# A change to a kernel

A Trainium2 kernel in raw Bass. Each change is traced through the code before it is run; then its result is given, and at the end why.

## The inputs

The reference program's inputs, by name, type and shape:

~~~text
L0_attn_hidden_states: float32 [16, 512, 256]
L0_attn_mu0: float32 [256]
L0_attn_W_x0: float32 [160, 256]
L0_attn_W_x2: float32 [256, 160]
L0_attn_x_bias: float32 [5, 256]
L0_attn_W_r: float32 [128, 256]
L0_attn_W_w1: float32 [64, 256]
L0_attn_W_w2: float32 [128, 64]
L0_attn_b_w2: float32 [128]
L0_attn_W_k: float32 [128, 256]
L0_attn_W_v: float32 [256, 256]
L0_attn_W_g: float32 [256, 256]
L0_attn_bonus: float32 [4, 32]
L0_attn_gn_weight: float32 [256]
L0_attn_gn_bias: float32 [256]
L0_attn_W_o: float32 [256, 256]
L0_ffn_w1: float32 [1024, 256]
L0_ffn_b1: float32 [1024]
L0_ffn_w2: float32 [256, 1024]
L0_ffn_b2: float32 [256]
~~~

## The kernel

This version passes the check below. Parts that the changes do not touch are left out, as marked.

~~~python
from contextlib import ExitStack
import concourse.bass as bass
from concourse import mybir
ALU = mybir.AluOpType
ACT = mybir.ActivationFunctionType
AX_X = mybir.AxisListType.X
F32 = mybir.dt.float32
F16 = mybir.dt.float16
U8 = mybir.dt.uint8
P = 128
LN_EPS = 1e-5
GN_EPS = 1e-5
def rwkv6_gated_ffn(nc, x, mu0, wx0, wx2, x_bias, wr, ww1, ww2, b_w2, wk, wv, wg, bonus,
                    gn_w, gn_b, wo, w1_rows, w1_cols, b1, w2_rows, w2_cols, b2,
                    ident, level_masks, head_ones, out):
    B, T, HID = x.shape
    HB = HID // P
    C = T // P
    NH = head_ones.shape[1]
    DK = P // NH
    DV = wv.shape[2] // NH
    VD = NH * DV
    NMU = x_bias.shape[2]
    R = wx0.shape[2] // 8
    GLR = ww2.shape[0] // 2
    MT = w1_rows.shape[1]
    Q = P // 2
    L = Q.bit_length() - 1
    HALF = Q // 2
    NQ = T // Q
    CH = C * NH
    HC = C // 2
    HT = HC * P
    HG = HC * NH
    HP = NH // 2
    BANK = 512
    MW, MR, MK, MV, MG = 1, 0, 2, 3, 4
    ORDER = (MW, MR, MK, MV, MG)
    with ExitStack() as ctx:
        def sb(name, shape, dt):
            return ctx.enter_context(nc.sbuf_tensor(name, shape, dt))
        def sem(name):
            return ctx.enter_context(nc.semaphore(name))
        front_ps = ctx.enter_context(nc.psum_tensor("front_ps", [P, 2 * 512], F32))
        back_ps = ctx.enter_context(nc.psum_tensor("back_ps", [P, 2 * 512], F32))
        hid_ps = ctx.enter_context(nc.psum_tensor("hid_ps", [P, 2, T], F32))
        ffn_ps = ctx.enter_context(nc.psum_tensor("ffn_ps", [P, HB, T], F32))
        mu0_s = sb("mu0_s", [P, HB], F32)
# ... lines 49 to 72 left out
        sign1 = sb("sign1", [P, HB, MT * P], F16)
        sign2 = sb("sign2", [P, MT, HID], F16)
        ident_s = sb("ident_s", [P, P], F32)
        ident_q = sb("ident_q", [P, Q], F32)
        masks_s = sb("masks_s", [P, L, HALF], U8)
        ones_s = sb("ones_s", [P, NH], F32)
        xt = sb("xt", [P, C, HID], F32)
        stats = sb("stats", [P, C, 6], F32)
        meanvar = sb("meanvar", [P, C, 2], F32)
        var_eps = sb("var_eps", [P, C], F32)
        rstd = sb("rstd", [P, C], F32)
        minus_half = sb("minus_half", [P, CH], F32)
        xnT = sb("xnT", [P, HB, T + 1], F32)
        xh = sb("xh", [P, HB, T], F16)
        xl = sb("xl", [P, HB, T], F16)
        delta = sb("delta", [P, HB, T], F32)
        y0 = sb("y0", [P, HB, T], F32)
# ... lines 90 to 110 left out
        RK = sb("RK", [P, 2, T], F32)
        Dw = [dF] + [sb(f"D{l}", [P, T >> l], F32) for l in range(1, L + 1)]
        zd = sb("zd", [P, T], F32)
        p0 = sb("p0", [P, CH], F32)
        Rx = sb("Rx", [P, 2, NQ * NH * HALF], F32)
        PT = sb("PT", [P, CH, Q], F32)
        Kt = sb("Kt", [P, C, P], F32)
# ... lines 118 to 138 left out
        zeros_ready = sem("zeros_ready")
# ... lines 140 to 143 left out
        setup_dve = sem("setup_dve")
# ... lines 145 to 152 left out
        xnT_psum = sem("xnT_psum")
        xnT_ready = sem("xnT_ready")
        xh_ready = sem("xh_ready")
        xl_ready = sem("xl_ready")
        delta_ready = sem("delta_ready")
        y0_ready = sem("y0_ready")
# ... lines 159 to 169 left out
        mus_psum = sem("mus_psum")
        yt_ready = sem("yt_ready")
        y_ready = sem("y_ready")
# ... lines 173 to 197 left out
        zd_ready = sem("zd_ready")
        D_ready = sem("D_ready")
        diag_psum = sem("diag_psum")
        p0_ready = sem("p0_ready")
        diag_done = sem("diag_done")
        rx_ready = sem("rx_ready")
        lev_psum = sem("lev_psum")
# ... lines 205 to 214 left out
        o_psum = [sem(f"o_psum{b}") for b in range(2)]
# ... lines 216 to 230 left out
        def wait(eng, s, value):
            if not (isinstance(value, int) and value <= 0):
                eng.wait_ge(s, value)
        def blocks(ap, half, m):
            return ap.rearrange("p (b two m) -> p b two m", two=2, m=m)[:, :, half, :]
        def decay_of(l, half):
            m = 1 << l
            return Dw[l][:, :].rearrange("p (b two) -> p b two", two=2)[:, :, half:half + 1]\
                .to_broadcast([P, T // (2 * m), m])
        def rows(eng, body):
            body((1, 0, 0), None, None)
            body((2, 1, 1), (1, 0, 0), None)
            body((3, 2, 2), (2, 1, 1), (1, 0, 0))
            with eng.Fori(2, B - 1) as i:
                before = eng.snap(i - 1)
                here = eng.snap(i + 0)
                after = eng.snap(i + 1)
                last = eng.snap(i + 2)
                body((last, after, after), (after, here, here), (here, before, before))
            body(None, (B, B - 1, B - 1), (B - 1, B - 2, B - 2))
            body(None, None, (B, B - 1, B - 1))
        def held(eng, value):
            if not isinstance(value, int):
                eng.lower_val(value)
            return value
        def later(row):
            return None if row and isinstance(row[2], int) and row[2] == 0 else row
        def do(step, row, *args):
            if row:
                step(*row, *args)
        block = ctx.enter_context(nc.Block())
        @block.sync
        def _(sp):
            def load_x(n, p, i):
                wait(sp, xnT_psum, p)
                sp.dma_start(xt[:, :, :], x_tok[i]).then_inc(x_loaded, 16)
            def load_residual(n, p, j):
                wait(sp, stored, 16 * p)
                sp.dma_start(xres[:, :, :], x_tok[j]).then_inc(xres_loaded, 16)
            def stack(n, p, _):
                sp.wait_ge(xph_ready, n)
                wait(sp, mus_psum, NMU * p)
                for row, k in enumerate((MR, MK, MV, MG)):
                    for q in range(4):
                        if row == 0 and q == 2:
                            sp.wait_ge(xpl_ready, n)
                        part = (xph, xph, xpl, xpl)[q]
                        sp.dma_start(xps[R * q:R * q + R, k, :], part[R * row:R * row + R, :])\
                            .then_inc(xps_loaded[k], 16)
            def store(n, p, j):
                for b in range(2):
                    sp.wait_ge(out_ready[b], n)
                sp.dma_start(out_tok[j], xres[:, :, :]).then_inc(stored, 16)
            load_x(1, 0, 0)
            for dst, src in first_loads:
                sp.dma_start(dst[:], src).then_inc(first_loaded, 16)
            for dst, src in loads:
                sp.dma_start(dst if dst is masks_f else dst[:], src).then_inc(const_loaded, 16)
            def body(A, F, K):
                do(stack, F)
                do(load_x, later(A))
                do(load_residual, K)
                do(store, K)
            rows(sp, body)
            sp.wait_ge(stored, 16 * B)
        @block.scalar
        def _(act):
# ... lines 298 to 300 left out
            act.dma_start(w2_cols_s, w2_cols).then_inc(ffn_w_loaded, 16)
            front_halves = front_ps[:, :].rearrange("p (a t) -> p a t", a=HB)
            hid_halves = hid_ps[:, :, :]
            def x_out(n, p, _):
                act.wait_ge(xnT_psum, n)
                wait(act, y_ready, NMU * p)
                act.activation(xnT[:, :, 1:T + 1], hid_halves, ACT.Copy).then_inc(xnT_ready, 1)
            def x_high(n, p, _):
                act.wait_ge(xnT_psum, n)
                wait(act, hid_psum, MT * p)
                act.activation(xh[:, :, :], hid_halves, ACT.Copy).then_inc(xh_ready, 1)
            def gelu(n, p, _, m):
                if m == 0 and isinstance(p, int) and p == 0:
                    act.wait_ge(alphas_ready, 1)
                act.wait_ge(hid_psum, MT * p + m + 1)
                wait(act, ffn2_done, MT * p + max(m - 1, 0))
                wait(act, hl_ready, MT * p + max(m - 1, 0))
                for dst, done in ((hh, hh_ready), (hf, gelu_done)):
                    act.activation(dst[:, m % 2, :], hid_ps[:, m % 2, :], ACT.Gelu,
                                   bias=b1_s[:, m:m + 1], scale=alpha1[:, m:m + 1]).then_inc(done, 1)
# ... lines 321 to 333 left out
            def xpw_tanhs(n, p, _):
                act.wait_ge(xpw_psum, n)
                wait(act, mus_psum, NMU * (p - 1) + 1)
                act.activation(xps[:, MW, :], front_ps[:, 0:T], ACT.Tanh).then_inc(xpw_high, 1)
                wait(act, xpw_ready, p)
                act.activation(xpt[:, 0, :], front_ps[:, 0:T], ACT.Tanh).then_inc(xpw_tanh, 1)
            def xp_tanhs(n, p, _):
                act.wait_ge(xp_psum, n)
                for k in (MR, MK, MV, MG):
                    wait(act, xps_loaded[k], 64 * p)
                act.activation(xph[:, :], front_ps[:, T:2 * T], ACT.Tanh).then_inc(xph_ready, 1)
                wait(act, xpl_ready, p)
                act.activation(xpt[:, 1, :], front_ps[:, T:2 * T], ACT.Tanh).then_inc(xp_tanh, 1)
            def y0_high(n, p, _):
                act.wait_ge(y0_ready, n)
                wait(act, xp_psum, p)
                act.activation(y0h[:, :, :], y0[:, :, :], ACT.Copy).then_inc(y0h_ready, 1)
            def w_tanh(n, p, _):
                act.wait_ge(w1_psum, n)
                wait(act, w2_psum, p)
                act.activation(wst[:, :], front_ps[:, 0:T], ACT.Tanh).then_inc(wsth_ready, 1)
                wait(act, wst_ready, p)
                act.activation(wt[:, :], front_ps[:, 0:T], ACT.Tanh).then_inc(wt_ready, 1)
            def decay(n, p, _):
                act.wait_ge(w2_psum, n)
                act.activation(ew[:, :], front_ps[:, 0:T], ACT.Exp, bias=bw2_s[:, 0:1])\
                    .then_inc(ew_ready, 1)
                act.wait_ge(ew_ready, n)
                wait(act, r_upd, L * (p - 1) + 1)
                wait(act, k_upd, L * (p - 1) + 1)
                wait(act, D_ready, L * (p - 1) + 1)
                act.activation(dF[:, :], ew[:, :], ACT.Exp, scale=-1.0).then_inc(d_ready, 1)
            def r_out(n, p, _):
                act.wait_ge(r_psum, n)
                wait(act, zd_ready, p)
                act.activation(rkF[:, 0, :], front_ps[:, T:2 * T], ACT.Copy).then_inc(r_ready, 1)
            def k_out(n, p, _):
                act.wait_ge(k_psum, n)
                act.activation(rkF[:, 1, :], front_ps[:, 0:T], ACT.Copy).then_inc(k_ready, 1)
            def v_out(n, p, _):
                act.wait_ge(v_psum, n)
                wait(act, o_psum[1], p)
                act.activation(vf[:, :, :].rearrange("p a b -> p (a b)"), front_ps[:, :], ACT.Copy)\
                    .then_inc(v_ready, 1)
            def g_tanh(n, p, _):
                act.wait_ge(g_psum, n)
                wait(act, sg_ready, p)
                act.activation(tg[:, :, :], front_halves, ACT.Tanh, scale=0.5).then_inc(tg_ready, 1)
            def kt_out(n, p, _):
                act.wait_ge(kt_psum, n)
                wait(act, u_psum, p)
                act.activation(Kt[:, :, :].rearrange("p c k -> p (c k)"), back_ps[:, 0:C * P], ACT.Copy)\
                    .then_inc(kt_ready, 1)
            def o_square(n, p, _, b):
                act.wait_ge(o_psum[b], n)
                wait(act, oT_psum[b], p)
                act.activation(on[:, b * HG:(b + 1) * HG, :].rearrange("p a b -> p (a b)"),
                               back_ps[:, b * BANK:(b + 1) * BANK], ACT.Square).then_inc(osq_ready[b], 1)
            def o_affine(n, p, _, a):
                act.wait_ge(oT_psum[a], n)
                for m in range(HB):
                    wait(act, s_psum[m], p)
                act.activation(og[:, a, :], back_ps[:, a * BANK:(a + 1) * BANK], ACT.Identity,
                               bias=gnb_s[:, a:a + 1], scale=gnw_s[:, a:a + 1]).then_inc(oT_ready[a], 1)
            def z_out(n, p, _):
                act.wait_ge(ffn2_done, MT * n)
                wait(act, gate_ready, p)
                for a in range(HB):
                    last = act.activation(zh[:, a, :], ffn_ps[:, a, :], ACT.Identity,
                                          bias=b2_s[:, a:a + 1], scale=alpha2[:, a:a + 1])
                last.then_inc(zh_ready, 1)
            def z_tanh(n, p, _):
                act.wait_ge(zh_ready, n)
                for b in range(2):
                    wait(act, sgt_ready[b], p)
                act.activation(gate[:, :, :], zh[:, :, :], ACT.Tanh).then_inc(tz_ready, 1)
            x_out(1, 0, 0)
            x_high(1, 0, 0)
            y0_high(1, 0, 0)
            act.wait_ge(ffn_w_loaded, 64)
            act.activation(w1_rows_s, w1_rows_s, ACT.Abs).then_inc(abs_done, 1)
            act.activation(w2_rows_s, w2_rows_s, ACT.Abs).then_inc(abs_done, 1)
            act.activation(sign1[:, :, :].rearrange("p a b -> p (a b)"), w1_cols_s, ACT.Sign)
            act.activation(sign2[:, :, :].rearrange("p a b -> p (a b)"), w2_cols_s, ACT.Sign)\
                .then_inc(sign_done, 1)
            act.wait_ge(setup_dve, 1)
            act.wait_ge(setup_pool, 1)
            def body(A, F, K):
                do(expand, K, 5)
                do(gelu, F, 5)
                do(k_out, F)
                do(kt_out, K)
                do(gelu, F, 6)
                do(gelu, F, 7)
                do(o_square, K, 0)
                do(o_square, K, 1)
                do(v_out, F)
                do(x_out, later(A))
                do(x_high, later(A))
                do(expand, F, 0)
                do(o_affine, K, 1)
                do(o_affine, K, 0)
                do(g_tanh, F)
                do(y0_high, later(A))
                do(gelu, A, 0)
                do(gelu, A, 1)
                do(z_out, F)
                do(z_tanh, F)
                do(xp_tanhs, A)
                do(xpw_tanhs, A)
                do(gelu, A, 2)
                do(expand, F, 1)
                do(gelu, A, 3)
                do(expand, F, 2)
                do(expand, F, 3)
                do(w_tanh, A)
                do(gelu, A, 4)
                do(expand, F, 4)
                do(decay, A)
                do(r_out, A)
            rows(act, body)
        @block.gpsimd
        def _(pool):
            pool.memset(Sx[:, :, :, :], 0.0)
            pool.memset(xnT[:, :, 0:1], 0.0)
            pool.memset(minus_half[:, :], -0.5).then_inc(zeros_ready, 1)
            def k_step(n, p, _, l):
                m = 1 << l
                pool.wait_ge(lev_psum, L * p + l + 1)
                if l:
                    pool.wait_ge(k_upd, L * p + l)
                    pool.wait_ge(D_ready, L * p + l)
                else:
                    pool.wait_ge(rk_taken, n)
                    pool.wait_ge(d_ready, n)
                early = blocks(RK[:, 1, :], 0, m)
                pool.tensor_tensor(early, early, decay_of(l, 1), ALU.mult).then_inc(k_upd, 1)
            def h_low(n, p, _, m):
                pool.wait_ge(gelu_done, MT * p + m + 1)
                wait(pool, ffn2_done, MT * p + max(m - 1, 0))
                pool.tensor_tensor(hl[:, m % 2, :], hf[:, m % 2, :], hh[:, m % 2, :], ALU.subtract)\
                    .then_inc(hl_ready, 1)
            def mix_sum(n, p, _, o):
                pool.wait_ge(yt_ready, NMU * p + o + 1)
                used = (w1_psum, r_psum, k_psum, v_psum, g_psum)
                wait(pool, used[o - 2], n) if o >= 2 else wait(pool, used[4 - o], p)
                pool.tensor_tensor(yy[:, o % 2, :].rearrange("p (a t) -> p a t", a=HB),
                                   yt[:, o % 2, :].rearrange("p (a t) -> p a t", a=HB),
                                   xnT[:, :, 1:T + 1], ALU.add).then_inc(y_ready, 1)
            def ln_power(n, p, _):
                pool.wait_ge(ln_var, n)
                wait(pool, xn_ready, p)
                pool.tensor_tensor(rstd[:, :], var_eps[:, :], minus_half[:, 0:C], ALU.pow)\
                    .then_inc(ln_rstd, 1)
            def diagonal_in(n, p, _):
                pool.wait_ge(p0_ready, n)
                wait(pool, o_psum[1], p)
                pool.tensor_tensor(PT[:, :, :], ident_q[:, :].unsqueeze(1).to_broadcast([P, CH, Q]),
                                   p0[:, :].unsqueeze(2).to_broadcast([P, CH, Q]), ALU.mult)\
                    .then_inc(diag_done, 1)
            def x_low(n, p, _):
                pool.wait_ge(xnT_ready, n)
                pool.wait_ge(xh_ready, n)
                pool.tensor_tensor(xl[:, :, :], xnT[:, :, 1:T + 1], xh[:, :, :], ALU.subtract)\
                    .then_inc(xl_ready, 1)
            def o_power(n, p, _, b):
                half = slice(b * HG, (b + 1) * HG)
                pool.wait_ge(ss_eps_ready[b], n)
                wait(pool, on_ready[b], p)
                pool.tensor_tensor(rs[:, half], ss[:, half], minus_half[:, half], ALU.pow)\
                    .then_inc(rs_ready[b], 1)
            pool.wait_ge(zeros_ready, 1)
            ln_power(1, 0, 0)
            x_low(1, 0, 0)
            pool.wait_ge(sign_done, 1)
            pool.memset(Rx[:, :, :], 0.0).then_inc(setup_pool, 1)
            pool.wait_ge(setup_dve, 1)
            pool.wait_ge(alphas_ready, 1)
            def body(A, F, K):
                do(diagonal_in, K)
                do(k_step, K, 0)
                do(h_low, F, 2)
                do(k_step, K, 1)
                do(mix_sum, F, 0)
                do(mix_sum, F, 1)
                do(k_step, K, 2)
                do(h_low, F, 3)
                do(k_step, K, 3)
                do(h_low, F, 4)
                do(mix_sum, F, 2)
                do(ln_power, later(A))
                do(k_step, K, 4)
                do(k_step, K, 5)
                do(h_low, F, 5)
                do(mix_sum, F, 3)
                do(h_low, F, 6)
                do(mix_sum, F, 4)
                do(h_low, F, 7)
                do(o_power, K, 0)
                do(o_power, K, 1)
                do(x_low, later(A))
                do(h_low, A, 0)
                do(h_low, A, 1)
            rows(pool, body)
        @block.vector
        def _(dve):
            step = [0]
            def then(ins):
                step[0] += 1
                ins.then_inc(su, 1)
                dve.wait_ge(su, step[0])
            def ln_stats_step(n, p, _):
                dve.wait_ge(x_loaded, 16 * n)
                for c in range(C):
                    last = dve.bn_stats(stats[:, c, :], xt[:, c, :])
                last.then_inc(ln_stats, 1)
                dve.wait_ge(zeros_ready, 1)
                dve.wait_ge(ln_stats, n)
                for c in range(C):
                    last = dve.bn_aggr(meanvar[:, c, :], stats[:, c, :])
                last.then_inc(ln_aggr, 1)
                dve.wait_ge(ln_aggr, n)
                wait(dve, ln_rstd, p)
                dve.tensor_scalar(var_eps[:, :], meanvar[:, :, 1], LN_EPS, None, ALU.add)\
                    .then_inc(ln_var, 1)
            def ln_apply(n, p, _):
                dve.wait_ge(ln_rstd, n)
                for c in range(C):
                    last = dve.tensor_scalar(xt[:, c, :], xt[:, c, :], meanvar[:, c, 0:1],
                                             rstd[:, c:c + 1], ALU.subtract, ALU.mult)
                last.then_inc(xn_ready, 1)
            def shift(n, p, _):
                dve.wait_ge(xnT_ready, n)
                dve.tensor_tensor(delta[:, :, :], xnT[:, :, 0:T], xnT[:, :, 1:T + 1], ALU.subtract)\
                    .then_inc(delta_ready, 1)
            def first_mix(n, p, _):
                dve.wait_ge(delta_ready, n)
                for a in range(HB):
                    last = dve.scalar_tensor_tensor(y0[:, a, :], delta[:, a, :], mu0_s[:, a:a + 1],
                                                    xnT[:, a, 1:T + 1], ALU.mult, ALU.add)
                last.then_inc(y0_ready, 1)
            def y0_low(n, p, _):
                dve.wait_ge(y0h_ready, n)
                dve.wait_ge(y0_ready, n)
                wait(dve, xp_psum, p)
                dve.tensor_tensor(y0l[:, :, :], y0[:, :, :], y0h[:, :, :], ALU.subtract)\
                    .then_inc(y0l_ready, 1)
            def split_xpw(n, p, _):
                dve.wait_ge(xpw_tanh, n)
                dve.wait_ge(xpw_high, n)
                low = slice(2 * R, 4 * R)
                dve.tensor_tensor(xps[low, MW, :], xpt[low, 0, :], xps[low, MW, :], ALU.subtract)\
                    .then_inc(xpw_ready, 1)
            def split_xp(n, p, _):
                dve.wait_ge(xp_tanh, n)
                for k in (MR, MK, MV, MG):
                    wait(dve, xps_loaded[k], 64 * p)
                dve.wait_ge(xph_ready, n)
                dve.tensor_tensor(xpl[:, :], xpt[:, 1, :], xph[:, :], ALU.subtract)\
                    .then_inc(xpl_ready, 1)
            def mix(n, p, _, o):
                k = ORDER[o]
                dve.wait_ge(mus_psum, NMU * p + o + 1)
                wait(dve, y_ready, NMU * p + max(o - 1, 0))
                for a in range(HB):
                    last = dve.scalar_tensor_tensor(yt[:, o % 2, a * T:(a + 1) * T],
                                                    front_ps[:, a * T:(a + 1) * T], xb_s[:, a, k:k + 1],
                                                    delta[:, a, :], ALU.add, ALU.mult)
                last.then_inc(yt_ready, 1)
            def split_w(n, p, _):
                dve.wait_ge(wt_ready, n)
                dve.wait_ge(wsth_ready, n)
                dve.tensor_tensor(wst[GLR:P, :], wt[GLR:P, :], wst[GLR:P, :], ALU.subtract)\
                    .then_inc(wst_ready, 1)
            def g_silu(n, p, _):
                dve.wait_ge(tg_ready, n)
                for b in range(2):
                    wait(dve, og_ready[b], p)
                dve.scalar_tensor_tensor(sg[:, :, :], tg[:, :, :], 1.0,
                                         front_ps[:, :].rearrange("p (a t) -> p a t", a=HB),
                                         ALU.add, ALU.mult).then_inc(sg_ready, 1)
            def z_silu(n, p, _):
                dve.wait_ge(tz_ready, n)
                dve.scalar_tensor_tensor(gate[:, :, :], gate[:, :, :], 1.0, zh[:, :, :],
                                         ALU.add, ALU.mult).then_inc(gate_ready, 1)
            def take(n, p, _):
                dve.wait_ge(r_ready, n)
                dve.wait_ge(k_ready, n)
                wait(dve, o_psum[1], p)
                dve.tensor_copy(RK[:, :, :], rkF[:, :, :]).then_inc(rk_taken, 1)
            def bonus_in(n, p, _):
                dve.wait_ge(r_ready, n)
                dve.wait_ge(k_ready, n)
                wait(dve, diag_psum, p)
                dve.scalar_tensor_tensor(zd[:, :], rkF[:, 0, :], u_s[:, 0:1], rkF[:, 1, :],
                                         ALU.mult, ALU.mult).then_inc(zd_ready, 1)
            def decays(n, p, _, levels):
                for l in levels:
                    pair = Dw[l - 1][:, :].rearrange("p (b two) -> p b two", two=2)
                    if l > 1:
                        dve.wait_ge(D_ready, L * p + l - 1)
                    else:
                        dve.wait_ge(d_ready, n)
                        wait(dve, k_upd, L * p)
                    dve.tensor_tensor(Dw[l][:, :], pair[:, :, 0], pair[:, :, 1], ALU.mult)\
                        .then_inc(D_ready, 1)
            def diagonal_out(n, p, _):
                dve.wait_ge(diag_psum, n)
                wait(dve, diag_done, p)
                dve.tensor_copy(p0[:, :].rearrange("p (b g) -> p b g", b=2),
                                back_ps[:, :].rearrange("p (b x) -> p b x", b=2)[:, :, 0:CH // 2]).then_inc(p0_ready, 1)
            def select(n, p, _, l):
                m = 1 << l
                before = held(dve, L * p + l) if l else n
                made = held(dve, L * p + l + 1)
                dve.wait_ge(setup_dve, 1)
                dve.wait_ge(sel_done if l else diag_done, before)
                dve.wait_ge(lev_psum, made)
                dst = PT[:, :, :].rearrange("p g (b two m) -> p g b two m", two=2, m=m)[:, :, :, 1, :]
                src = back_ps[:, :].rearrange("p (g x) -> p g x", x=Q)[:, :, 0:HALF].rearrange("p g (b m) -> p g b m", m=m)
                msk = masks_s[:, l, :].rearrange("p (b m) -> p b m", m=m).unsqueeze(1)\
                    .to_broadcast([P, CH, HALF // m, m])
                dve.copy_predicated(dst, msk, src).then_inc(sel_done, 1)
            def r_step(n, p, _, l):
                m = 1 << l
                dve.wait_ge(rx_ready, L * p + l + 1)
                if l:
                    dve.wait_ge(D_ready, L * p + l)
                    dve.wait_ge(r_upd, L * p + l)
                else:
                    dve.wait_ge(rk_taken, n)
                    dve.wait_ge(d_ready, n)
                late = blocks(RK[:, 0, :], 1, m)
                dve.tensor_tensor(late, late, decay_of(l, 0), ALU.mult).then_inc(r_upd, 1)
            def states(n, p, _):
                dve.wait_ge(u_psum, n)
# ... lines 670 to 679 left out
            def spread(n, p, _):
                dve.wait_ge(st_ready, (NQ - 1) * n)
                wait(dve, o_psum[1], p)
                for h in range(NH):
                    q = slice(DK * h, DK * h + DK)
                    last = dve.tensor_copy(Sx[q, :, h % HP, :], St[q, :, :])
                last.then_inc(sx_ready, 1)
            def o_variance(n, p, _, b):
                half = slice(b * HG, (b + 1) * HG)
                dve.wait_ge(osq_ready[b], n)
                dve.tensor_reduce(ss[:, half], on[:, half, :], AX_X, ALU.add).then_inc(ss_ready[b], 1)
                dve.wait_ge(ss_ready[b], n)
                dve.tensor_scalar(ss[:, half], ss[:, half], DV * GN_EPS, None, ALU.add)\
                    .then_inc(ss_eps_ready[b], 1)
            def o_normalise(n, p, _, b):
                half = slice(b * HG, (b + 1) * HG)
                dve.wait_ge(rs_ready[b], n)
                dve.tensor_tensor(on[:, half, :],
                                  back_ps[:, b * BANK:(b + 1) * BANK].rearrange("p (g v) -> p g v", v=DV),
                                  rs[:, half].unsqueeze(2).to_broadcast([P, HG, DV]), ALU.mult)\
                    .then_inc(on_ready[b], 1)
            def o_gate(n, p, _, a):
                dve.wait_ge(oT_ready[a], n)
                dve.wait_ge(sg_ready, n)
                dve.tensor_tensor(og[:, a, :], og[:, a, :], sg[:, a, :], ALU.mult).then_inc(og_ready[a], 1)
            def s_gate(n, p, _, m):
                dve.wait_ge(s_psum[m], n)
                dve.wait_ge(gate_ready, n)
                wait(dve, outT_psum[m], p)
                dve.tensor_tensor(sgt[:, m, :], back_ps[:, m * BANK:(m + 1) * BANK], gate[:, m, :], ALU.mult)\
                    .then_inc(sgt_ready[m], 1)
            def residual(n, p, _, m):
                chan = slice(m * P, (m + 1) * P)
                dve.wait_ge(outT_psum[m], n)
                dve.wait_ge(xres_loaded, 16 * n)
                dve.tensor_tensor(xres[:, :, chan],
                                  back_ps[:, m * BANK:(m + 1) * BANK].rearrange("p (c h) -> p c h", c=C),
                                  xres[:, :, chan], ALU.add).then_inc(out_ready[m], 1)
            ln_stats_step(1, 0, 0)
            ln_apply(1, 0, 0)
            dve.wait_ge(first_loaded, 16 * len(first_loads))
            shift(1, 0, 0)
            first_mix(1, 0, 0)
            dve.wait_ge(const_loaded, 16 * len(loads))
            full_masks = masks_f.rearrange("p (l k) -> p l k", k=P // 2)
            for j in range(2):
                half = slice(j * Q, (j + 1) * Q)
# ... lines 727 to 742 left out
            dve.tensor_scalar(gnb_s[:, :], gnb_s[:, :], 0.5, None, ALU.mult)
            dve.tensor_scalar(b2_s[:, :], b2_s[:, :], 0.5, None, ALU.mult).then_inc(setup_dve, 1)
            y0_low(1, 0, 0)
            dve.wait_ge(abs_done, 2)
# ... lines 747 to 749 left out
            dve.tensor_scalar(alpha2[:, :], alpha2[:, :], 0.5 / (MT * P), None, ALU.mult)\
                .then_inc(alphas_ready, 1)
            dve.wait_ge(setup_dve, 1)
            dve.wait_ge(alphas_ready, 1)
            dve.wait_ge(setup_pool, 1)
            def body(A, F, K):
                do(mix, F, 0)
                do(r_step, K, 1)
                do(select, K, 0)
                do(mix, F, 1)
                do(r_step, K, 2)
                do(select, K, 1)
                do(r_step, K, 3)
                do(decays, K, range(4, 7))
                do(split_w, F)
                do(mix, F, 2)
                do(select, K, 2)
                do(r_step, K, 4)
                do(ln_stats_step, later(A))
                do(select, K, 3)
                do(mix, F, 3)
                do(r_step, K, 5)
                do(select, K, 4)
                do(select, K, 5)
                do(z_silu, K)
                do(mix, F, 4)
                do(states, K)
                do(spread, K)
                do(ln_apply, later(A))
                do(decays, F, range(1, 4))
                do(o_variance, K, 0)
                do(o_variance, K, 1)
                do(take, F)
                do(bonus_in, F)
                do(o_normalise, K, 1)
                do(o_normalise, K, 0)
                do(shift, later(A))
                do(first_mix, later(A))
                do(o_gate, K, 1)
                do(o_gate, K, 0)
                do(g_silu, F)
                do(y0_low, later(A))
                do(r_step, F, 0)
                do(s_gate, K, 1)
                do(s_gate, K, 0)
                do(residual, K, 1)
                do(residual, K, 0)
                do(split_xpw, A)
                do(split_xp, A)
                do(diagonal_out, F)
            rows(dve, body)
        @block.tensor
        def _(pe):
            def mm(dst, pairs, start=True, stop=True):
                for k, (a, b) in enumerate(pairs):
                    last = pe.matmul(dst, a, b, start=start and k == 0, stop=stop and k == len(pairs) - 1,
                                     skip_group_check=True)
                return last
            def x_transpose(n, p, _):
                pe.wait_ge(xn_ready, n)
                wait(pe, gelu_done, MT * p)
                for c in range(C):
                    for a in range(HB):
                        last = pe.transpose(hid_ps[:, a, c * P:(c + 1) * P],
                                            xt[:, c, a * P:(a + 1) * P], ident_s[:, :])
                last.then_inc(xnT_psum, 1)
            def mix_rank(n, p, _):
                pe.wait_ge(y0l_ready, n)
                wait(pe, sg_ready, p)
                for k, done in ((0, xpw_psum), (1, xp_psum)):
                    cols = slice(k * P, (k + 1) * P)
                    mm(front_ps[:, k * T:(k + 1) * T],
                       [(w[:, a, cols], y[:, a, :]) for a in range(HB)
                        for w, y in ((wx0_h, y0h), (wx0_l, y0h), (wx0_h, y0l))]).then_inc(done, 1)
            def ffn1(n, p, _, m):
                if m == 0:
                    pe.wait_ge(xh_ready, n)
                    pe.wait_ge(xl_ready, n)
                wait(pe, gelu_done, MT * p + max(m - 1, 0))
                mm(hid_ps[:, m % 2, :], [(sign1[:, a, m * P:(m + 1) * P], part[:, a, :])
                                         for a in range(HB) for part in (xh, xl)]).then_inc(hid_psum, 1)
            def ffn2(n, p, _, m):
                if m == 0:
                    wait(pe, zh_ready, p)
                pe.wait_ge(hl_ready, MT * p + m + 1)
                for a in range(HB):
                    last = mm(ffn_ps[:, a, :], [(sign2[:, m, a * P:(a + 1) * P], part[:, m % 2, :])
                                                for part in (hh, hl)], start=m == 0, stop=m == MT - 1)
                last.then_inc(ffn2_done, 1)
            def mus(n, p, _, o):
# ... lines 840 to 845 left out
                if o == 1:
                    pe.wait_ge(yt_ready, NMU * p + 1)
                if o == 2:
                    pe.wait_ge(wt_ready, n)
                    pe.wait_ge(yt_ready, NMU * p + 2)
                if o == 3:
                    pe.wait_ge(ew_ready, n)
# ... lines 853 to 855 left out
                for a in range(HB):
                    last = mm(front_ps[:, a * T:(a + 1) * T], [(wx2_s[:, k, a * P:(a + 1) * P], xps[:, k, :])])
                last.then_inc(mus_psum, 1)
            def project(dst, w, o):
                return mm(dst, [(w[:, a, :], yy[:, o % 2, a * T:(a + 1) * T]) for a in range(HB)])
            def w_rank(n, p, _):
                pe.wait_ge(yt_ready, NMU * p + 2)
                pe.wait_ge(y_ready, NMU * p + 1)
                project(front_ps[:, 0:T], ww1_s, 0).then_inc(w1_psum, 1)
            def w_proj(n, p, _):
                pe.wait_ge(yt_ready, NMU * p + 3)
                pe.wait_ge(wst_ready, n)
                mm(front_ps[:, 0:T], [(ww2_h[:, :], wst[:, :]), (ww2_l[:, :], wst[:, :])])\
                    .then_inc(w2_psum, 1)
            def r_proj(n, p, _):
                pe.wait_ge(y_ready, NMU * p + 2)
                project(front_ps[:, T:2 * T], wr_s, 1).then_inc(r_psum, 1)
            def k_proj(n, p, _):
                pe.wait_ge(yt_ready, NMU * p + 4)
                pe.wait_ge(y_ready, NMU * p + 3)
                project(front_ps[:, 0:T], wk_s, 2).then_inc(k_psum, 1)
            def v_proj(n, p, _):
                pe.wait_ge(yt_ready, NMU * p + 5)
                pe.wait_ge(y_ready, NMU * p + 4)
                for c in range(C):
                    last = mm(front_ps[:, c * VD:(c + 1) * VD],
                              [(yy[:, 1, a * T + c * P:a * T + (c + 1) * P], wv_s[:, a, :])
                               for a in range(HB)])
                last.then_inc(v_psum, 1)
            def g_proj(n, p, _):
                pe.wait_ge(v_ready, n)
                pe.wait_ge(y_ready, NMU * p + 5)
                for a in range(HB):
                    last = project(front_ps[:, a * T:(a + 1) * T], wg_s[:, :, a * P:(a + 1) * P], 4)
                last.then_inc(g_psum, 1)
            back_groups = back_ps[:, :].rearrange("p (g x) -> p g x", x=Q)
            def diagonal(n, p, _):
                pe.wait_ge(setup_dve, 1)
                pe.wait_ge(zd_ready, n)
                for b in range(2):
                    wait(pe, out_ready[b], p)
                for i in range(NQ):
                    c, j = i // 2, i % 2
                    for hp in range(2):
                        pair, col = slice(hp * Q, (hp + 1) * Q), hp * BANK + c * HP
                        last = mm(back_ps[j * Q:(j + 1) * Q, col:col + HP],
                                  [(zd[pair, i * Q:(i + 1) * Q], ones_s[pair, hp * HP:(hp + 1) * HP])])
                last.then_inc(diag_psum, 1)
            def level(n, p, _, l):
                expanded = held(pe, L * p + l + 1)
                done = held(pe, L * p + l)
                pe.wait_ge(setup_dve, 1)
                pe.wait_ge(rx_ready, expanded)
                if l:
                    pe.wait_ge(k_upd, done)
                    pe.wait_ge(sel_done, done)
                else:
                    pe.wait_ge(rk_taken, n)
                    pe.wait_ge(p0_ready, n)
                for i in range(NQ):
                    c, j = i // 2, i % 2
                    for hp in range(2):
# ... lines 918 to 922 left out
            def k_transpose(n, p, _):
                pe.wait_ge(k_upd, L * n)
                pe.wait_ge(sel_done, L * n)
                for c in range(C):
                    last = pe.transpose(back_ps[:, c * P:(c + 1) * P], RK[:, 1, c * P:(c + 1) * P],
                                        ident_s[:, :])
                last.then_inc(kt_psum, 1)
            def updates(n, p, _):
                taken = held(pe, L * n)
                pe.wait_ge(setup_dve, 1)
                pe.wait_ge(kt_ready, n)
                pe.wait_ge(v_ready, n)
                pe.wait_ge(sel_done, taken)
                for i in [*range(0, NQ - 1, 2), *range(1, NQ - 1, 2)]:
                    c, s = i // 2, slice((i % 2) * Q, (i % 2 + 1) * Q)
# ... lines 938 to 971 left out
            def o_transpose(n, p, _, a):
                pe.wait_ge(on_ready[a], n)
                onf = on[:, :, :].rearrange("p (a c h) v -> p a c (h v)", a=HB, c=C)
                for c in range(C):
                    last = pe.transpose(back_ps[:, a * BANK + c * P:a * BANK + (c + 1) * P],
                                        onf[:, a, c, :], ident_s[:, :])
                last.then_inc(oT_psum[a], 1)
            def o_proj(n, p, _, m):
                for a in range(HB):
                    pe.wait_ge(og_ready[a], n)
                mm(back_ps[:, m * BANK:(m + 1) * BANK],
                   [(wo_s[:, a, m * P:(m + 1) * P], og[:, a, :]) for a in range(HB)]).then_inc(s_psum[m], 1)
            def s_transpose(n, p, _, m):
                pe.wait_ge(sgt_ready[m], n)
                for c in range(C):
                    last = pe.transpose(back_ps[:, m * BANK + c * P:m * BANK + (c + 1) * P],
                                        sgt[:, m, c * P:(c + 1) * P], ident_s[:, :])
                last.then_inc(outT_psum[m], 1)
# ... lines 990 to 994 left out
            def body(A, F, K):
                do(r_proj, F)
                do(level, K, 4)
                do(mus, F, 3)
                do(ffn2, F, 4)
                do(level, K, 5)
                do(k_proj, F)
                do(k_transpose, K)
                do(mus, F, 4)
                do(updates, K)
                do(ffn2, F, 5)
                do(ffn1, F, 7)
                do(v_proj, F)
                do(attend_states, K)
                do(attend, K, 0)
                do(attend, K, 1)
                do(ffn2, F, 6)
                do(x_transpose, later(A))
                do(ffn2, F, 7)
                do(g_proj, F)
                do(o_transpose, K, 1)
                do(ffn1, A, 0)
                do(o_transpose, K, 0)
                do(ffn1, A, 1)
                do(o_proj, K, 1)
                do(o_proj, K, 0)
                do(mix_rank, A)
                do(s_transpose, K, 1)
                do(s_transpose, K, 0)
                do(ffn1, A, 2)
                do(ffn2, A, 0)
                do(diagonal, F)
                do(ffn1, A, 3)
                do(level, F, 0)
                do(mus, A, 0)
                do(ffn2, A, 1)
                do(level, F, 1)
                do(ffn2, A, 2)
                do(mus, A, 1)
                do(ffn1, A, 4)
                do(ffn1, A, 5)
                do(w_rank, A)
                do(level, F, 2)
                do(mus, A, 2)
                do(level, F, 3)
                do(ffn1, A, 6)
                do(w_proj, A)
                do(ffn2, A, 3)
            rows(pe, body)
def _layouts(np, a):
    P_ = 128
    T_, R_, NH_, L_ = 512, 32, 4, 7
    HID_ = a["L0_attn_W_r"].shape[1]
    def cols(v):
        return v.reshape(-1, P_).T
    def lhsT(w):
        return w.T.reshape(-1, P_, w.shape[0]).transpose(1, 0, 2)
# ... lines 1052 to 1057 left out
    return {
# ... lines 1059 to 1061 left out
        "wx2": np.tile(a["L0_attn_W_x2"].reshape(HID_, 5, R_).transpose(2, 1, 0), (4, 1, 1)),
        "x_bias": a["L0_attn_x_bias"].reshape(5, -1, P_).transpose(2, 1, 0),
        "wr": lhsT(a["L0_attn_W_r"]),
        "ww1": np.tile(lhsT(a["L0_attn_W_w1"]), (1, 1, 2)),
        "ww2": np.tile(a["L0_attn_W_w2"].T, (2, 1)),
# ... lines 1067 to 1084 left out
def kernel(**inputs):
# ... lines 1086 to 1092 left out
    for name, a in laid.items():
        feed[f"in_{name}"] = a
        args[name] = nc.dram_tensor(f"in_{name}", a.shape, mybir.dt.from_np(a.dtype), kind="ExternalInput").ap()
    y = nc.dram_tensor("out_y", laid["x"].shape, F32, kind="ExternalOutput").ap()
# ... lines 1097 to 1100 left out
~~~

## The check

Each version is built for the chip and then run in the instruction-level simulator with its race detector on. The run must end, and the outputs must be finite and agree with the reference within bounds. A version can fail by a data race, a semaphore race, a deadlock, NaN or inf, wrong values, a read of memory that it has not written, or a refusal by the build. The simulator fills memory that was never written with NaN and refuses most reads of bytes that still belong to an earlier tile. The race detector takes semaphore waits and drains, with what follows from them, as order. Queue order serves between TensorE's matmuls and transposes, except in the row-tile case below; on another engine it does not order a compute instruction's write after an earlier compute instruction's read, whatever the distance. It also counts as data races, when nothing orders them, two engines on one PSUM bank and 32-partition quadrant, reads included; two matmuls from different row tiles of one tiling mode into one bank and quadrant; and two Pool instructions in which different Q7 cores both read or both write the same 16 partitions, the cores being counted from each operand's start partition. A wait on an engine's compute instruction covers its earlier compute instructions. Most reads of SBUF or PSUM bytes last written under another tensor's name are refused, padding included.

## Change 1, to the kernel above

~~~diff
--- before.py
+++ after.py
@@ -73,7 +73,7 @@
         sign1 = sb("sign1", [P, HB, MT * P], F16)
         sign2 = sb("sign2", [P, MT, HID], F16)
         ident_s = sb("ident_s", [P, P], F32)
-        ident_q = sb("ident_q", [P, Q], F32)
+        ident_q = sb("ident_q", [P, Q], U8)
         masks_s = sb("masks_s", [P, L, HALF], U8)
         ones_s = sb("ones_s", [P, NH], F32)
         xt = sb("xt", [P, C, HID], F32)
@@ -82,7 +82,7 @@
         var_eps = sb("var_eps", [P, C], F32)
         rstd = sb("rstd", [P, C], F32)
         minus_half = sb("minus_half", [P, CH], F32)
-        xnT = sb("xnT", [P, HB, T + 1], F32)
+        xnT = sb("xnT", [P, HB, T], F32)
         xh = sb("xh", [P, HB, T], F16)
         xl = sb("xl", [P, HB, T], F16)
         delta = sb("delta", [P, HB, T], F32)
@@ -111,7 +111,6 @@
         RK = sb("RK", [P, 2, T], F32)
         Dw = [dF] + [sb(f"D{l}", [P, T >> l], F32) for l in range(1, L + 1)]
         zd = sb("zd", [P, T], F32)
-        p0 = sb("p0", [P, CH], F32)
         Rx = sb("Rx", [P, 2, NQ * NH * HALF], F32)
         PT = sb("PT", [P, CH, Q], F32)
         Kt = sb("Kt", [P, C, P], F32)
@@ -198,7 +197,6 @@
         zd_ready = sem("zd_ready")
         D_ready = sem("D_ready")
         diag_psum = sem("diag_psum")
-        p0_ready = sem("p0_ready")
         diag_done = sem("diag_done")
         rx_ready = sem("rx_ready")
         lev_psum = sem("lev_psum")
@@ -268,8 +266,10 @@
                 wait(sp, stored, 16 * p)
                 sp.dma_start(xres[:, :, :], x_tok[j]).then_inc(xres_loaded, 16)
             def stack(n, p, _):
+                held(sp, n)
+                used = held(sp, NMU * p)
+                wait(sp, mus_psum, used)
                 sp.wait_ge(xph_ready, n)
-                wait(sp, mus_psum, NMU * p)
                 for row, k in enumerate((MR, MK, MV, MG)):
                     for q in range(4):
                         if row == 0 and q == 2:
@@ -304,7 +304,7 @@
             def x_out(n, p, _):
                 act.wait_ge(xnT_psum, n)
                 wait(act, y_ready, NMU * p)
-                act.activation(xnT[:, :, 1:T + 1], hid_halves, ACT.Copy).then_inc(xnT_ready, 1)
+                act.activation(xnT[:, :, :], hid_halves, ACT.Copy).then_inc(xnT_ready, 1)
             def x_high(n, p, _):
                 act.wait_ge(xnT_psum, n)
                 wait(act, hid_psum, MT * p)
@@ -455,7 +455,7 @@
         @block.gpsimd
         def _(pool):
             pool.memset(Sx[:, :, :, :], 0.0)
-            pool.memset(xnT[:, :, 0:1], 0.0)
+            pool.memset(PT[:, :, :], 0.0)
             pool.memset(minus_half[:, :], -0.5).then_inc(zeros_ready, 1)
             def k_step(n, p, _, l):
                 m = 1 << l
@@ -479,23 +479,12 @@
                 wait(pool, used[o - 2], n) if o >= 2 else wait(pool, used[4 - o], p)
                 pool.tensor_tensor(yy[:, o % 2, :].rearrange("p (a t) -> p a t", a=HB),
                                    yt[:, o % 2, :].rearrange("p (a t) -> p a t", a=HB),
-                                   xnT[:, :, 1:T + 1], ALU.add).then_inc(y_ready, 1)
+                                   xnT[:, :, :], ALU.add).then_inc(y_ready, 1)
             def ln_power(n, p, _):
                 pool.wait_ge(ln_var, n)
                 wait(pool, xn_ready, p)
                 pool.tensor_tensor(rstd[:, :], var_eps[:, :], minus_half[:, 0:C], ALU.pow)\
                     .then_inc(ln_rstd, 1)
-            def diagonal_in(n, p, _):
-                pool.wait_ge(p0_ready, n)
-                wait(pool, o_psum[1], p)
-                pool.tensor_tensor(PT[:, :, :], ident_q[:, :].unsqueeze(1).to_broadcast([P, CH, Q]),
-                                   p0[:, :].unsqueeze(2).to_broadcast([P, CH, Q]), ALU.mult)\
-                    .then_inc(diag_done, 1)
-            def x_low(n, p, _):
-                pool.wait_ge(xnT_ready, n)
-                pool.wait_ge(xh_ready, n)
-                pool.tensor_tensor(xl[:, :, :], xnT[:, :, 1:T + 1], xh[:, :, :], ALU.subtract)\
-                    .then_inc(xl_ready, 1)
             def o_power(n, p, _, b):
                 half = slice(b * HG, (b + 1) * HG)
                 pool.wait_ge(ss_eps_ready[b], n)
@@ -504,13 +493,11 @@
                     .then_inc(rs_ready[b], 1)
             pool.wait_ge(zeros_ready, 1)
             ln_power(1, 0, 0)
-            x_low(1, 0, 0)
             pool.wait_ge(sign_done, 1)
             pool.memset(Rx[:, :, :], 0.0).then_inc(setup_pool, 1)
             pool.wait_ge(setup_dve, 1)
             pool.wait_ge(alphas_ready, 1)
             def body(A, F, K):
-                do(diagonal_in, K)
                 do(k_step, K, 0)
                 do(h_low, F, 2)
                 do(k_step, K, 1)
@@ -531,7 +518,6 @@
                 do(h_low, F, 7)
                 do(o_power, K, 0)
                 do(o_power, K, 1)
-                do(x_low, later(A))
                 do(h_low, A, 0)
                 do(h_low, A, 1)
             rows(pool, body)
@@ -563,15 +549,20 @@
                                              rstd[:, c:c + 1], ALU.subtract, ALU.mult)
                 last.then_inc(xn_ready, 1)
             def shift(n, p, _):
-                dve.wait_ge(xnT_ready, n)
-                dve.tensor_tensor(delta[:, :, :], xnT[:, :, 0:T], xnT[:, :, 1:T + 1], ALU.subtract)\
+                dve.wait_ge(xnT_psum, n)
+                dve.tensor_tensor(delta[:, :, 1:T], hid_ps[:, :, 0:T - 1], hid_ps[:, :, 1:T], ALU.subtract)
+                dve.tensor_scalar(delta[:, :, 0:1], hid_ps[:, :, 0:1], -1.0, None, ALU.mult)\
                     .then_inc(delta_ready, 1)
             def first_mix(n, p, _):
                 dve.wait_ge(delta_ready, n)
                 for a in range(HB):
                     last = dve.scalar_tensor_tensor(y0[:, a, :], delta[:, a, :], mu0_s[:, a:a + 1],
-                                                    xnT[:, a, 1:T + 1], ALU.mult, ALU.add)
+                                                    hid_ps[:, a, :], ALU.mult, ALU.add)
                 last.then_inc(y0_ready, 1)
+            def x_low(n, p, _):
+                dve.wait_ge(xh_ready, n)
+                dve.tensor_tensor(xl[:, :, :], hid_ps[:, :, :], xh[:, :, :], ALU.subtract)\
+                    .then_inc(xl_ready, 1)
             def y0_low(n, p, _):
                 dve.wait_ge(y0h_ready, n)
                 dve.wait_ge(y0_ready, n)
@@ -637,11 +628,14 @@
                         wait(dve, k_upd, L * p)
                     dve.tensor_tensor(Dw[l][:, :], pair[:, :, 0], pair[:, :, 1], ALU.mult)\
                         .then_inc(D_ready, 1)
-            def diagonal_out(n, p, _):
+            def diagonal_put(n, p, _):
                 dve.wait_ge(diag_psum, n)
-                wait(dve, diag_done, p)
-                dve.tensor_copy(p0[:, :].rearrange("p (b g) -> p b g", b=2),
-                                back_ps[:, :].rearrange("p (b x) -> p b x", b=2)[:, :, 0:CH // 2]).then_inc(p0_ready, 1)
+                wait(dve, o_psum[1], p)
+                dst = PT[:, :, :].rearrange("p (b g) m -> p b g m", b=2)
+                src = back_ps[:, :].rearrange("p (b x) -> p b x", b=2)[:, :, 0:CH // 2].unsqueeze(3)\
+                    .to_broadcast([P, 2, CH // 2, Q])
+                msk = ident_q[:, :].unsqueeze(1).unsqueeze(1).to_broadcast([P, 2, CH // 2, Q])
+                dve.copy_predicated(dst, msk, src).then_inc(diag_done, 1)
             def select(n, p, _, l):
                 m = 1 << l
                 before = held(dve, L * p + l) if l else n
@@ -720,6 +714,7 @@
             dve.wait_ge(first_loaded, 16 * len(first_loads))
             shift(1, 0, 0)
             first_mix(1, 0, 0)
+            x_low(1, 0, 0)
             dve.wait_ge(const_loaded, 16 * len(loads))
             full_masks = masks_f.rearrange("p (l k) -> p l k", k=P // 2)
             for j in range(2):
@@ -785,6 +780,7 @@
                 do(o_normalise, K, 0)
                 do(shift, later(A))
                 do(first_mix, later(A))
+                do(x_low, later(A))
                 do(o_gate, K, 1)
                 do(o_gate, K, 0)
                 do(g_silu, F)
@@ -796,7 +792,7 @@
                 do(residual, K, 0)
                 do(split_xpw, A)
                 do(split_xp, A)
-                do(diagonal_out, F)
+                do(diagonal_put, F)
             rows(dve, body)
         @block.tensor
         def _(pe):
@@ -823,8 +819,9 @@
                         for w, y in ((wx0_h, y0h), (wx0_l, y0h), (wx0_h, y0l))]).then_inc(done, 1)
             def ffn1(n, p, _, m):
                 if m == 0:
-                    pe.wait_ge(xh_ready, n)
+                    pe.wait_ge(xnT_ready, n)
                     pe.wait_ge(xl_ready, n)
+                    pe.wait_ge(y0_ready, n)
                 wait(pe, gelu_done, MT * p + max(m - 1, 0))
                 mm(hid_ps[:, m % 2, :], [(sign1[:, a, m * P:(m + 1) * P], part[:, a, :])
                                          for a in range(HB) for part in (xh, xl)]).then_inc(hid_psum, 1)
@@ -868,6 +865,7 @@
                 mm(front_ps[:, 0:T], [(ww2_h[:, :], wst[:, :]), (ww2_l[:, :], wst[:, :])])\
                     .then_inc(w2_psum, 1)
             def r_proj(n, p, _):
+                pe.wait_ge(yt_ready, NMU * p + 3)
                 pe.wait_ge(y_ready, NMU * p + 2)
                 project(front_ps[:, T:2 * T], wr_s, 1).then_inc(r_psum, 1)
             def k_proj(n, p, _):
@@ -911,7 +909,7 @@
                     pe.wait_ge(sel_done, done)
                 else:
                     pe.wait_ge(rk_taken, n)
-                    pe.wait_ge(p0_ready, n)
+                    pe.wait_ge(diag_done, n)
                 for i in range(NQ):
                     c, j = i // 2, i % 2
                     for hp in range(2):
~~~

### Trace

1. The hunks in order.
 - `ident_q` becomes U8, and `xnT` loses its leading column (T+1 to T).
 - `p0` and `p0_ready` go away.
 - `stack` lowers two values with `held` and waits `mus_psum` before `xph_ready`.
 - `x_out` writes all of `xnT`.
 - Pool zeroes `PT` instead of column 0 of `xnT`, and `mix_sum` indexes `xnT[:, :, :]`.
 - Pool loses `diagonal_in` and `x_low`.
 - DVE `shift`, `first_mix` and the new DVE `x_low` read `hid_ps`.
 - `diagonal_put` replaces `diagonal_out`, writing `PT` from `back_ps` under mask `ident_q`.
 - `ffn1` m=0 waits on `xnT_ready`, `xl_ready` and `y0_ready`.
 - `r_proj` gains a `yt_ready` wait.
 - `level` 0 waits on `diag_done` instead of `p0_ready`.

2. `ident_q` as U8. It now serves only as the mask of `copy_predicated`, in the same role as `masks_s`, also U8. Its writer lies in the setup lines left out between 727 and 742, so the conversion cannot be seen. `setup_dve` follows those lines, and DVE waits on it before its body.

3. `PT` contents. Does any element stay unwritten now that `diagonal_in` no longer overwrites the whole tile? `pool.memset(PT[:, :, :], 0.0)` precedes the memset that increments `zeros_ready`. DVE executes `dve.wait_ge(zeros_ready, 1)` in `ln_stats_step(1, 0, 0)`, and a wait on a Pool instruction covers its earlier ones. So the zeros precede the first `diagonal_put`. Later rows keep off-diagonal zeros or the previous row's values at positions `select` rewrites, provided the masks are the same each row, and they are constants.

4. `PT` and `back_ps` around `diagonal_put`. For row n it waits `diag_psum` n and `o_psum[1]` p. With n=2, p=1, attention of row 1 has finished reading `PT`. `level` 0 waits `diag_done` n before PE overwrites `back_ps`. `select` 0 waits `diag_done` at `before = n`. The PE queue holds `attend(K, 1)` before `diagonal(F)` in the same trip, so the `o_psum[1]` wait closes no cycle.

5. `stack`, `r_proj`. `stack` waits on the same two semaphores in the other order, with no thresholds altered. `r_proj` waits `yt_ready` NMU*p+3, which `mix(F, 2)` gives. `mix(F, 2)` waits `mus_psum` NMU*p+3, given by `mus(A, 2)` in the previous trip of PE. The preceding DVE entries `select(K, 0)` and `select(K, 1)` need `level` 0 and 1, also from the previous trip. There is no cycle. For the first row, `mix(F, 2)` also follows `split_w`, fed by `w_tanh(A)` of the previous trip.

6. Write-after-read on `delta`. `shift` used to wait `xnT_ready`, which followed `y_ready` NMU*p and so the last `mix`. It now waits only `xnT_psum` n. Does a `mix` of row p still read `delta`? `x_transpose` waits `xn_ready` n, incremented by `ln_apply`, which stands after `mix(F, 4)` on DVE. The wait covers the earlier DVE instructions, so the order holds through PE.

7. `x_low` and `ffn1`. `x_low` waits `xh_ready` n. `x_high` waited `hid_psum` MT*p, so the previous row's `ffn1` reads of `xl` are done. `ffn1` m=0 overwrites `hid_ps` bank 0 after `xnT_ready` (ACT's `x_out`), `xl_ready` (through it `xh_ready`) and `y0_ready` (through `first_mix` and, via `delta_ready`, `shift`). The PE write is therefore behind every reader. m=1 follows on the same PE queue.

8. Who reads `hid_ps` together? `hid_ps` is `[P, 2, T]` F32 with T=512, so each of the two slabs is 2048 bytes, one bank, on all four quadrants. In the first row PE runs `x_transpose` and `last.then_inc(xnT_psum, 1)`.
 ACT then runs `act.wait_ge(xnT_psum, n)`, no second wait because p=0, and `act.activation(xnT[:, :, :], hid_halves, ACT.Copy)`, which reads both banks. `x_high` reads both again.
 DVE passes `dve.wait_ge(first_loaded, 16 * len(first_loads))`, a DMA count, then `dve.wait_ge(xnT_psum, n)` and reads `hid_ps[:, :, 0:T - 1]` and `hid_ps[:, :, 1:T]`, again both banks.

9. Does anything order step 8's two readers? For ACT before DVE, DVE would have to wait `xnT_ready` or `xh_ready`. The diff removes `dve.wait_ge(xnT_ready, n)` from `shift`, and `first_mix` waits only `delta_ready`. `xh_ready` is waited on first in `x_low`, which comes later. For DVE before ACT, ACT would have to wait `delta_ready` or `y0_ready`. Its first such wait is in `y0_high`, after both `x_out` and `x_high`. So `shift` and `first_mix` stand unordered with `x_out` and `x_high` on the same bank and quadrant. The Trainium skill's PSUM page says ScalarE and VectorE reads of one bank and quadrant collide, read against read included, and that a different column of the bank does not help. The check counts that pair as a race.

10. A middle trip, row n=3. ACT's `x_out` waits `xnT_psum` 3 and `y_ready` 10. DVE's `shift` waits `xnT_psum` 3. Between `do(x_out, later(A))`, `do(x_high, later(A))` on ACT and `do(shift, later(A))`, `do(first_mix, later(A))` on DVE, DVE waits in `o_normalise(K)` on `rs_ready`, which leads back to Pool `o_power` and ACT `o_square`, the latter before `x_out` on ACT. `take` waits `r_ready` and `k_ready`, likewise earlier on ACT. The pair is again unordered. The last trip with a later row has the same lines.

11. A second matter in `shift`: `tensor_tensor` takes both inputs from `hid_ps`. The PSUM page of the Trainium skill allows a VectorE instruction one tensor input from PSUM; with two, the second is read as zeros and no error is reported. On the chip `delta` would then hold the previous token alone instead of the difference, a wrong value. Whether the build refuses it the printed lines do not show. `first_mix` and `x_low` each take one PSUM and one SBUF tensor, which is legal.

12. Removal of `p0` and of the leading column. No printed line still names `p0`, `p0_ready`, `diagonal_in` or `diagonal_out`. The parts of `level` and of setup left out are not guessed at. Column 0 of `delta` comes from `hid_ps[:, :, 0:1]` times -1.0, equal to zero minus x. `delta` is then fully written.

13. Weighing. The fault met on every schedule is the unordered ACT and DVE reading of both `hid_ps` banks, present in the first row. The two-PSUM-input subtraction of step 11 is a separate fault, which would surface as wrong values or as a refusal if something checks it. The forecast is a data race on the `hid_ps` banks.

Verdict before the run: it fails with a data race (chance of passing: 8 in 100).

### Result

The version was refused by the build.

~~~text
AssertionError: tensor_tensor: in0 and in1 cannot both be in PSUM; an instruction reads at most one non-scalar input from PSUM (copy one to SBUF first)
  line 1095, in kernel: rwkv6_gated_ffn(nc, out=y, **args)
  line 524, in rwkv6_gated_ffn: @block.vector
  line 715, in _: shift(1, 0, 0)
  line 553, in shift: dve.tensor_tensor(delta[:, :, 1:T], hid_ps[:, :, 0:T - 1], hid_ps[:, :, 1:T], ALU.subtract)
~~~

## Trying a fix

Step 11 found this fault: the message's line 553 is its `shift` subtraction, reached from line 715 for row 1. The repair supplies one operand from `xnT`. It also mends the race of steps 8 to 10 by making `shift` wait for both ACT copies.

~~~diff
--- before.py
+++ after.py
@@ -550,6 +550,7 @@
                 last.then_inc(xn_ready, 1)
             def shift(n, p, _):
-                dve.wait_ge(xnT_psum, n)
-                dve.tensor_tensor(delta[:, :, 1:T], hid_ps[:, :, 0:T - 1], hid_ps[:, :, 1:T], ALU.subtract)
+                dve.wait_ge(xnT_ready, n)
+                dve.wait_ge(xh_ready, n)
+                dve.tensor_tensor(delta[:, :, 1:T], xnT[:, :, 0:T - 1], hid_ps[:, :, 1:T], ALU.subtract)
                 dve.tensor_scalar(delta[:, :, 0:1], hid_ps[:, :, 0:1], -1.0, None, ALU.mult)\
                     .then_inc(delta_ready, 1)
~~~

The subtraction has one PSUM input, and its SBUF input holds the same F32 values. Waiting for `xnT_ready` and `xh_ready` puts all DVE reads of `hid_ps` behind both ACT reads; `ffn1` already waits for the DVE readers. `x_high` needs nothing from DVE after `shift`, so no cycle appears. What remains is the first build of `diagonal_put`, with its broadcast patterns and the left-out writer of the U8 `ident_q`. Chance of passing: 82 in 100.

The patched version passed the check.

The pass confirms that one SBUF operand satisfies the build, and that the version as patched, not run on a chip, shows no race. The patch cures the fault; `diagonal_put` needed no mending. No run had the new operand without the new waits, so the race was never shown by itself. Given up are part of the move to `hid_ps`, since `shift` reads `xnT` again, and any overlap of `shift` with ACT's two copies.

## Why change 1 failed

The Trainium skill's PSUM page allows a VectorE instruction one tensor input from PSUM, and the build enforces it while the instruction is emitted. Before the change both inputs of the subtraction came from `xnT` in SBUF. The bank race was never reached; what kept DVE off those banks before the change was that `shift` and `first_mix` also read `xnT` and left `hid_ps` alone.

On a chip. The build refuses this version, so no program exists and nothing reaches a chip.

The trace in hindsight. Step 11 found the line and the rule, but closed with "Whether the build refuses it the printed lines do not show". Step 13 then called it "a separate fault", allowed a refusal only "if something checks it", and forecast the race. Its claim that the race is met on every schedule, and the verdict of a data race, were false: the build stopped before any schedule existed. The check's own text lists "a refusal by the build" among failures. An operand rule readable from one instruction can be tested as that instruction is emitted, before any schedule exists, so it ranks ahead of a simulated race.

The race reasoning of steps 8 to 10 fits the printed lines, but no run tested it alone: the build stopped the failing version, and the patched version already had the waits.

To carry over. When a change gives a VectorE instruction an input in PSUM, count its PSUM tensor inputs, pointer scalars aside: one is allowed, and the build refused the `tensor_tensor` that had two. Rank such an operand fault ahead of any race in the same version.
